# Output stage: eight-deep x and gate buffers carved from retired regions, early staging of the last projection quarter, and a split final piece

A Trainium2 kernel in raw Bass for eight cores, reviewed for correctness before it was run.

## The reference

~~~python
import numpy as np
import jax
import jax.numpy as jnp
def _softmax(x, axis=-1):
    return jax.nn.softmax(x, axis=axis)
def _gelu(x):
    return jax.nn.gelu(x, approximate=True)
def _silu(x):
    return jax.nn.silu(x)
def _sigmoid(x):
    return jax.nn.sigmoid(x)
def _layernorm(x, axis=-1, eps=1e-5):
    m = jnp.mean(x, axis=axis, keepdims=True)
    v = jnp.var(x, axis=axis, keepdims=True)
    return (x - m) / jnp.sqrt(v + eps)
def _scatter_add(tgt, idx, src, axis=0):
    return tgt.at[idx].add(src)
def _segment_sum(src, seg, n):
    return jax.ops.segment_sum(src, seg, n)
kernel_name = 'mk_recurrent_d1_jaxref_4096_7d1c74'
def setup_inputs(seed: int = 0):
    np.random.seed(seed)
    _w = jnp.asarray
    def _L0_attn_setup():
        import jax, jax.numpy as jnp
        import numpy as np
        from jax import lax
        BLOCK_LEN = 128
        NEG_INF = -1000000000.0
        key = jax.random.key(seed)
        ks = jax.random.split(key, 8)
        N, L, Dm = (2, 8192, 4096)
        W, H, dh = (1024, 16, 64)
        s = lambda fan: 1.0 / np.sqrt(fan)
        return {'inputs': jax.random.normal(ks[0], (N, L, Dm), jnp.float32), 'conv_w': jax.random.normal(ks[1], (3, Dm, 3 * W), jnp.float32) * s(3 * Dm), 'conv_b': jnp.zeros((3 * W,), jnp.float32), 'wq': jax.random.normal(ks[2], (W, H, dh), jnp.float32) * s(W), 'bq': jnp.zeros((H, dh), jnp.float32), 'wk': jax.random.normal(ks[3], (W, H, dh), jnp.float32) * s(W), 'bk': jnp.zeros((H, dh), jnp.float32), 'wv': jax.random.normal(ks[4], (W, H, dh), jnp.float32) * s(W), 'bv': jnp.zeros((H, dh), jnp.float32), 'wo': jax.random.normal(ks[5], (H, dh, W), jnp.float32) * s(H * dh), 'bo': jnp.zeros((W,), jnp.float32), 'proj_w': jax.random.normal(ks[6], (W, Dm), jnp.float32) * s(W), 'proj_b': jnp.zeros((Dm,), jnp.float32)}
    _L0_attn_in = _L0_attn_setup()
    def _L0_ffn_setup():
        import jax, jax.numpy as jnp
        import numpy as np
        K_TOP = 8
        key = jax.random.key(seed)
        k1, k2, k3 = jax.random.split(key, 3)
        B, S, H, E = (4, 4096, 4096, 64)
        hidden_states = jax.random.normal(k1, (B, S, H), dtype=jnp.float32)
        router_weight = jax.random.normal(k2, (E, H), dtype=jnp.float32)
        router_bias = jnp.zeros((E,), dtype=jnp.float32)
        expert_bias = jax.random.normal(k3, (E, H), dtype=jnp.float32) * 0.1
        return {'hidden_states': hidden_states, 'router_weight': router_weight, 'router_bias': router_bias, 'expert_bias': expert_bias}
    _L0_ffn_in = _L0_ffn_setup()
    _d = {
        "L0_attn_inputs": _L0_attn_in["inputs"],
        "L0_attn_conv_w": _L0_attn_in["conv_w"],
        "L0_attn_conv_b": _L0_attn_in["conv_b"],
        "L0_attn_wq": _L0_attn_in["wq"],
        "L0_attn_bq": _L0_attn_in["bq"],
        "L0_attn_wk": _L0_attn_in["wk"],
        "L0_attn_bk": _L0_attn_in["bk"],
        "L0_attn_wv": _L0_attn_in["wv"],
        "L0_attn_bv": _L0_attn_in["bv"],
        "L0_attn_wo": _L0_attn_in["wo"],
        "L0_attn_bo": _L0_attn_in["bo"],
        "L0_attn_proj_w": _L0_attn_in["proj_w"],
        "L0_attn_proj_b": _L0_attn_in["proj_b"],
        "L0_ffn_router_weight": _L0_ffn_in["router_weight"],
        "L0_ffn_router_bias": _L0_ffn_in["router_bias"],
        "L0_ffn_expert_bias": _L0_ffn_in["expert_bias"],
    }
    _x0 = _d["L0_attn_inputs"]
    _d["L0_attn_inputs"] = jax.random.normal(jax.random.fold_in(jax.random.key(seed), 1), (2, 4096, 4096), dtype=_x0.dtype)
    del _x0
    return _d
def reference(L0_attn_inputs, L0_attn_conv_w, L0_attn_conv_b, L0_attn_wq, L0_attn_bq, L0_attn_wk, L0_attn_bk, L0_attn_wv, L0_attn_bv, L0_attn_wo, L0_attn_bo, L0_attn_proj_w, L0_attn_proj_b, L0_ffn_router_weight, L0_ffn_router_bias, L0_ffn_expert_bias):
    def _L0_attn_ref(inputs, conv_w, conv_b, wq, bq, wk, bk, wv, bv, wo, bo, proj_w, proj_b):
        import jax, jax.numpy as jnp
        import numpy as np
        from jax import lax
        BLOCK_LEN = 128
        NEG_INF = -1000000000.0
        N, L, Dm = inputs.shape
        x = lax.conv_general_dilated(inputs, conv_w, window_strides=(1,), padding='SAME', dimension_numbers=('NWC', 'WIO', 'NWC')) + conv_b
        q, k, v = jnp.split(x, 3, axis=-1)
        W_ = q.shape[-1]
        nb = L // BLOCK_LEN
        q = q.reshape(N * nb, BLOCK_LEN, W_)
        k = k.reshape(N * nb, BLOCK_LEN, W_)
        v = v.reshape(N * nb, BLOCK_LEN, W_)
        dh = wq.shape[-1]
        qh = jnp.einsum('btd,dhe->bthe', q, wq) + bq
        kh = jnp.einsum('btd,dhe->bthe', k, wk) + bk
        vh = jnp.einsum('btd,dhe->bthe', v, wv) + bv
        scale = 1.0 / jnp.sqrt(jnp.asarray(dh, qh.dtype))
        scores = jnp.einsum('bqhe,bkhe->bhqk', qh * scale, kh)
        causal = jnp.tril(jnp.ones((BLOCK_LEN, BLOCK_LEN), bool))
        scores = jnp.where(causal, scores, NEG_INF)
        p = jax.nn.softmax(scores, axis=-1)
        o = jnp.einsum('bhqk,bkhe->bqhe', p, vh)
        o = jnp.einsum('bqhe,hed->bqd', o, wo) + bo
        o = o.reshape(N, L, W_)
        return o @ proj_w + proj_b
    def _L0_ffn_ref(hidden_states, router_weight, router_bias, expert_bias):
        import jax, jax.numpy as jnp
        import numpy as np
        K_TOP = 8
        B, S, H = hidden_states.shape
        E = router_weight.shape[0]
        T = B * S
        flat = hidden_states.reshape(T, H)
        logits = jnp.einsum('th,eh->te', flat, router_weight) + router_bias
        scores = jax.nn.softmax(logits, axis=-1)
        topk_w, topk_idx = jax.lax.top_k(scores, K_TOP)
        w_sum = topk_w.sum(axis=-1, keepdims=True)
        w_dense = jnp.zeros((T, E), dtype=scores.dtype).at[jnp.arange(T)[:, None], topk_idx].add(topk_w)
        bias_mix = jnp.einsum('te,eh->th', w_dense, expert_bias)
        out = flat * w_sum + bias_mix
        return out.reshape(B, S, H)
    x = L0_attn_inputs
    xn = _layernorm(x, axis=-1)
    s = _L0_attn_ref(xn, L0_attn_conv_w, L0_attn_conv_b, L0_attn_wq, L0_attn_bq, L0_attn_wk, L0_attn_bk, L0_attn_wv, L0_attn_bv, L0_attn_wo, L0_attn_bo, L0_attn_proj_w, L0_attn_proj_b)
    g = _silu(_L0_ffn_ref(xn, L0_ffn_router_weight, L0_ffn_router_bias, L0_ffn_expert_bias))
    x = x + s * g
    return x
~~~

## The kernel before

This version passed the check below.

~~~python
import contextlib
import numpy as np
import concourse.bass as bass
import concourse.mybir as mybir
from concourse.bass_utils import run_bass_kernel_spmd
F32 = mybir.dt.float32
BF16 = mybir.dt.bfloat16
AF = mybir.ActivationFunctionType
ALU = mybir.AluOpType
AX = mybir.AxisListType
D = 4096
NCH = 32
EPS = 1e-5
NF = 3
NU = 3
LOOK = 2
UNITS = 8
B_V = 0
B_F = 131072
B_U = B_F + NF * 6144
B_CV = B_U + NU * 4096
CVR = 8
B_KH = B_CV + CVR * 2048
B_TA = B_KH + 16384
B_TB = B_TA + 2048
B_PB = B_TB + 2048
B_PT = B_PB + 2048
B_QR = B_PT + 2048
AL_BYTES = B_QR + 2048
class Sem:
    def __init__(self, es, nc, name):
        self.h = es.enter_context(nc.semaphore(name))
        self.n = 0
class Eng:
    def __init__(self, sem):
        self.sem = sem
        self.ops = []
        self.got = {}
    def wait(self, *toks):
        for t in toks:
            if t is None:
                continue
            s, v = t
            if self.got.get(s.h.name, 0) >= v:
                continue
            self.got[s.h.name] = v
            self.ops.append(lambda e, s=s, v=v: e.wait_ge(s.h, v))
    def do(self, f, *toks, tok=False):
        self.wait(*toks)
        if not tok:
            self.ops.append(f)
            return None
        self.sem.n += 1
        self.ops.append(lambda e: f(e).then_inc(self.sem.h, 1))
        return (self.sem, self.sem.n)
    def dma(self, sem, out, in_, *toks):
        self.wait(*toks)
        sem.n += 16
        self.ops.append(lambda e: e.dma_start(out=out, in_=in_).then_inc(sem.h, 16))
        return (sem, sem.n)
    def run(self, e):
        for f in self.ops:
            f(e)
def build_program():
    nc = bass.Bass("TRN2", target_bir_lowering=False)
    def din(name, shape):
        return nc.dram_tensor(name, shape, F32, kind="ExternalInput").ap()
    d_x = din("x", [8, 128, D])
    d_xe = din("xe", [4, D])
    d_cw = din("cw", [24, 8, 128, 1536])
    d_wq = din("wq", [8, 128, 1024])
    d_wk = din("wk", [8, 128, 1024])
    d_wv = din("wv", [1024, 1024])
    d_wo = din("wo", [1024, 1024])
    d_pw = din("pw", [1024, D])
    d_rw = din("rw", [128, 2048])
    d_eb = din("eb", [64, D])
    d_cb = din("cbT", [128, 24])
    d_bq = din("bqT", [128, 8])
    d_bk = din("bkT", [128, 8])
    d_bv = din("bvT", [128, 8])
    d_bo = din("boT", [128, 8])
    d_pb = din("pb", [32, 128])
    d_rb = din("rbT", [128, 1])
    d_i128 = din("i128", [128, 128])
    d_mask4 = din("mask4", [128, 512])
    d_ones = din("ones2", [64, 128])
    d_out = nc.dram_tensor("out", [8, 128, D], F32, kind="ExternalOutput").ap()
    def dint(name, shape):
        return nc.dram_tensor(name, shape, BF16, kind="Internal").ap()
    d_qh = dint("qhs", [128, 8192])
    d_pt = dint("pts", [16, 128, 1024])
    d_pbs = nc.dram_tensor("pbs", [2, 32, 128], BF16, kind="Internal").ap()
    with contextlib.ExitStack() as es:
        def sb(name, shape, dt):
            return es.enter_context(nc.sbuf_tensor(name, shape, dt))
        t_i128 = sb("tI128", [128, 128], BF16)
        t_i128f = sb("tI128f", [128, 128], F32)
        t_mask4 = sb("tMask4", [128, 512], BF16)
        t_ones = sb("tOnes", [128, 128], BF16)
        t_pb = sb("tPb", [32, 128], F32)
        t_pbh = sb("tPbh", [32, 128], BF16)
        t_pbl = sb("tPbl", [32, 128], BF16)
        t_cbT = sb("tCbT", [128, 24], F32)
        t_bqT = sb("tBqT", [128, 8], F32)
        t_bkT = sb("tBkT", [128, 8], F32)
        t_bvT = sb("tBvT", [128, 8], F32)
        t_boT = sb("tBoT", [128, 8], F32)
        t_rbT = sb("tRbT", [128, 1], F32)
        t_mv = sb("tMv", [128, 18], F32)
        t_sd = sb("tSd", [128, 9], F32)
        t_rh = sb("tRh", [128, 9], F32)
        t_nmh = sb("tNmh", [128, 9], F32)
        t_eps = sb("tEps", [128, 1], F32)
        t_wsum = sb("tWsum", [128, 8], F32)
        t_sc = sb("tSc", [128, 8], F32)
        t_scb = sb("tScb", [128, 8], F32)
        t_wmT = sb("tWmT", [64, 1024], BF16)
        t_edge = sb("tEdge", [128, 128], F32)
        t_nm = sb("tNm", [128, 32], F32)
        t_rs = sb("tRs", [128, 32], F32)
        t_rr = sb("tRr", [128, 32], F32)
        AL = sb("AL", [128, AL_BYTES // 2], BF16)
        PS = es.enter_context(nc.psum_tensor("PS", [128, 4096], F32))
        def bfv(off, cols, parts=128):
            return AL[0:parts, off // 2:off // 2 + cols]
        def f32v(off, cols, parts=128):
            return AL[0:parts, off // 2:off // 2 + 2 * cols].bitcast(F32)
        def bank(b, n=1):
            return PS[:, 512 * b:512 * (b + n)]
        xn = f32v(B_V, 8 * D).rearrange("p (j f) -> p j f", j=8)
        vreg = bfv(B_V, 65536).rearrange("p (j c f) -> p j c f", j=8, c=NCH)
        fsl = [f32v(B_F + 6144 * i, 1536).rearrange("p (t f) -> p t f", t=3) for i in range(NF)]
        fq = [f32v(B_F + 6144 * i, 1024) for i in range(NF)]
        usl = [bfv(B_U + 4096 * i, 2048).rearrange("p (v c f) -> p v c f", v=4, c=4) for i in range(NU)]
        uq = [bfv(B_U + 4096 * i, 1024) for i in range(NU)]
        cvr = [bfv(B_CV + 2048 * i, 1024) for i in range(CVR)]
        kh = bfv(B_KH, 8192).rearrange("p (c t) -> p c t", c=8)
        ta = f32v(B_TA, 512)
        tb = f32v(B_TB, 512)
        xe = f32v(B_F, D, 4)
        rwT = f32v(B_CV, 2048).rearrange("p (c e) -> p c e", c=NCH)
        stats = f32v(B_CV + 8192, 9 * 48)
        esb = [f32v(B_KH + 4128 * i, 516).rearrange("p (c f) -> p c f", c=2) for i in range(3)]
        osb = [f32v(B_KH + 4128 * i + 2064, 516).rearrange("p (c f) -> p c f", c=2) for i in range(3)]
        lgT = f32v(B_KH, 512)
        lgt = f32v(B_KH + 4096, 512)
        t8a = f32v(B_KH + 6144, 64)
        nm8 = f32v(B_KH + 6400, 8)
        rs8 = f32v(B_KH + 6432, 8)
        ts8 = f32v(B_KH + 6464, 8)
        def vslice(c0, n):
            return [vreg[:, j, c0:c0 + n, :].rearrange("p c f -> p (c f)") for j in range(8)]
        wvb = [kh[:, c, :] for c in range(8)]
        oT = vslice(0, 4)
        wob = vslice(4, 4)
        ptl = [vreg[:, n // 2, 8 + 4 * (n % 2):12 + 4 * (n % 2), :].rearrange("p c f -> p (c f)")
               for n in range(16)]
        vh = vslice(16, 4)
        pwx = vslice(20, 12)
        pwb = [[z[:, 1024 * i:1024 * i + 1024] for z in pwx] for i in range(3)] + [wvb]
        ao = cvr
        pbf = bfv(B_PB, 1024)
        pts = bfv(B_PT, 1024)
        qr = [bfv(B_QR + 1024 * i, 512).rearrange("p (q t) -> p q t", q=4) for i in range(2)]
        ebv = bfv(B_U, D, 64)
        pbhl = AL[64:128, B_U // 2:B_U // 2 + D]
        stg = [f32v(B_F + 4096 * i, 1024) for i in range(4)]
        xg = [vreg[:, 4 + i, 8:16, :].rearrange("p c f -> p (c f)").bitcast(F32) for i in range(4)]
        gw = [vreg[:, i, 8:16, :].rearrange("p c f -> p (c f)").bitcast(F32) for i in range(4)]
        sem = {}
        def S(name):
            if name not in sem:
                sem[name] = Sem(es, nc, name)
            return sem[name]
        PE, DV, AC, GP, SY = (Eng(S(n)) for n in ("cPE", "cDV", "cAC", "cGP", "cSY"))
        def mm(out, lhsT, rhs, start, stop, *toks, tok=False, skip=False):
            return PE.do(lambda e: e.matmul(out, lhsT, rhs, start=start, stop=stop,
                                            skip_group_check=skip), *toks, tok=tok)
        def tr(out, in_, ident, *toks, tok=False):
            return PE.do(lambda e: e.transpose(out, in_, ident), *toks, tok=tok)
        def tt(eng, out, a, b, op, *toks, tok=True):
            return eng.do(lambda e: e.tensor_tensor(out, a, b, op), *toks, tok=tok)
        def act(out, in_, func, *toks, bias=0.0, scale=1.0, accum=None, tok=True):
            if accum is None:
                return AC.do(lambda e: e.activation(out, in_, func, bias=bias, scale=scale),
                             *toks, tok=tok)
            return AC.do(lambda e: e.activation(out, in_, func, bias=bias, scale=scale,
                                                accum_out=accum), *toks, tok=tok)
        k_xe = SY.dma(S("sXE"), xe, d_xe)
        VP = (3, 1, 2, 0)
        SLOT = (0, 2, 1, 3, 4, 6, 5, 7)
        HALF = ((0, 4, 1, 5), (2, 6, 3, 7))
        def xt(j):
            return xn[:, SLOT[j], :]
        k_x = [None] * 8
        for hf in range(2):
            for j in HALF[hf]:
                k_x[j] = [SY.dma(S(f"sX{j}{q}"), xt(j)[:, 2048 * q:2048 * q + 2048],
                                 d_x[j][:, 2048 * q:2048 * q + 2048]) for q in range(2)]
            if hf == 0:
                k_rw = SY.dma(S("sRW"), rwT.rearrange("p c e -> p (c e)"), d_rw)
        k_i128f = AC.dma(S("sC0"), t_i128f[:], d_i128)
        for t, d in ((t_cbT, d_cb), (t_bqT, d_bq), (t_bkT, d_bk),
                     (t_bvT, d_bv), (t_boT, d_bo), (t_rbT, d_rb), (t_pb, d_pb)):
            AC.dma(S("sC1"), t[:], d)
        k_c1 = (S("sC1"), S("sC1").n)
        for t, d in ((t_i128[:], d_i128), (t_mask4[:], d_mask4), (t_ones[64:128, :], d_ones)):
            GP.dma(S("sC2"), t, d)
        k_c2 = (S("sC2"), S("sC2").n)
        k_eps = DV.do(lambda e: e.memset(t_eps[:], 4.0 * EPS), tok=True)
        def ln_stats(j, src, rows, loads, c0, c1):
            s0 = 48 * j
            k = None
            for c in range(c0, c1):
                k = DV.do(lambda e, c=c: e.bn_stats(stats[rows, s0 + 6 * c:s0 + 6 * c + 6],
                                                    src[rows, 512 * c:512 * c + 512]),
                          loads[c * len(loads) // 8], tok=(c == 7))
            return k
        def ln_agg(j, rows, k):
            s0 = 48 * j
            return DV.do(lambda e: e.bn_aggr(t_mv[rows, 2 * j:2 * j + 2], stats[rows, s0:s0 + 48]),
                         k, tok=True)
        def ln_root(j, rows, k):
            return act(t_sd[rows, j:j + 1], t_mv[rows, 2 * j + 1:2 * j + 2], AF.Sqrt, k, k_eps,
                       bias=t_eps[rows, :], scale=4.0)
        def ln_var(j, rows, k):
            return ln_root(j, rows, ln_agg(j, rows, k))
        def ln_coef(j, rows, k):
            k = DV.do(lambda e: e.reciprocal(t_rh[rows, j:j + 1], t_sd[rows, j:j + 1]), k, tok=True)
            return DV.do(lambda e: e.tensor_scalar(t_nmh[rows, j:j + 1], t_mv[rows, 2 * j:2 * j + 1],
                                                   t_rh[rows, j:j + 1], -1.0, ALU.mult, ALU.mult),
                         k, tok=True)
        def ln_apply(j, src, rows, k, n, qs=None):
            w = D // n
            out = []
            for q in range(n) if qs is None else qs:
                sl = src[rows, w * q:w * q + w]
                out.append(act(sl, sl, AF.Identity, k, bias=t_nmh[rows, j:j + 1],
                               scale=t_rh[rows, j:j + 1]))
            return out
        r4 = slice(0, 4)
        k = ln_var(8, r4, ln_stats(8, xe, r4, [k_xe], 0, 8))
        k_xen = ln_apply(8, xe, r4, ln_coef(8, r4, k), 1)[0]
        ed = PS[:, 0:128].rearrange("p (c s) -> p c s", c=NCH)
        for c in range(NCH):
            k_ed = tr(ed[:, c, :], xe[0:4, 128 * c:128 * c + 128], t_i128f[0:4, 0:4],
                      k_xen, k_i128f, tok=(c == NCH - 1))
        all_r = slice(0, 128)
        k_xn = [None] * 8
        k_co = [None] * 8
        k_sd = None
        def coef(j):
            k_co[j] = ln_coef(j, all_r, k_sd)
        def apply(j, qs):
            k_xn[j] = (k_xn[j] or []) + ln_apply(j, xt(j), all_r, k_co[j], 4, qs)
        for i, j in enumerate(HALF[0]):
            ln_stats(j, xt(j), all_r, k_x[j], 0, 2)
            if i:
                coef(HALF[0][i - 1])
                apply(HALF[0][i - 1], range(4))
            k_sd = ln_var(j, all_r, ln_stats(j, xt(j), all_r, k_x[j], 2, 8))
            if i == 1:
                k_edge = act(t_edge[:], PS[:, 0:128], AF.Identity, k_ed)
        coef(HALF[0][3])
        apply(HALF[0][3], [0])
        W_AT = {30: 0, 34: 1, 38: 2, 42: 3, 53: 4, 55: 5, 57: 6, 59: 7}
        stream = []
        ui = []
        nu = 0
        slot = -1000
        for p in range(24):
            for g in range(UNITS):
                if g == 2 and p in (8, 16):
                    stream += [("q" if p == 8 else "k", 0, i) for i in range(UNITS)]
                    slot = 0 if p == 16 else slot
                if slot in W_AT:
                    stream.append(("w", 0, W_AT[slot]))
                stream.append(("conv", p, g))
                slot += 1
        for kind, _, _ in stream:
            ui.append(nu % NU)
            nu += kind != "w"
        f_free = [[k_ed] for _ in range(NF)]
        u_free = [None] * NU
        tb_free = [None]
        u_ready = [None] * len(stream)
        def prep(n):
            if n >= len(stream):
                return
            kind, p, g = stream[n]
            f, u = n % NF, ui[n]
            if kind == "conv":
                k = SY.dma(S(f"sF{f}"), fsl[f].rearrange("p t f -> p (t f)"), d_cw[p, g], *f_free[f])
                us = usl[u].rearrange("p v c f -> p v (c f)")
                k1 = act(us[:, 0::3, :], fsl[f][:, 0::2, :], AF.Copy, k, u_free[u], scale=2.0)
                st = tb
                k2 = tt(DV, st, fsl[f][:, 0, :], fsl[f][:, 2, :], ALU.add, k, tb_free[0])
                tt(DV, us[:, 1, :], st, fsl[f][:, 1, :], ALU.add, k2, u_free[u], tok=False)
                k3 = tt(DV, us[:, 2, :], st, fsl[f][:, 1, :], ALU.subtract)
                f_free[f] = [k1, k3]
                tb_free[0] = k3
                u_ready[n] = [k1, k3]
            elif kind == "w":
                k = SY.dma(S(f"sF{f}"), fq[f], d_wv[128 * g:128 * g + 128, :], *f_free[f])
                rd["wv"] = GP.do(lambda e: e.tensor_copy(wvb[g], fq[f]), k, a[7 if g < 4 else 15]["s0"],
                                 a[7 if g < 4 else 15]["s1"], tok=True)
                f_free[f] = [rd["wv"]]
            else:
                src = d_wq if kind == "q" else d_wk
                k = SY.dma(S(f"sF{f}"), fq[f], src[g], *f_free[f])
                k1 = DV.do(lambda e: e.tensor_copy(uq[u], fq[f]), k, u_free[u], tok=True)
                f_free[f] = [k1]
                u_ready[n] = [k1]
        drip = []
        def dripped(n):
            for _ in range(n):
                if drip:
                    drip.pop(0)()
        p_lg = bank(4)
        k_v = [None] * NCH
        k_rt = None
        k_eo = [None, None]
        eo_free = [[], [], []]
        rd = {}
        def h2(a):
            return a.rearrange("p (h f) -> p h f", h=2)
        b_free = [None] * 4
        k_m = [None] * 4
        def conv0(n, cc):
            _, p, g = stream[n]
            u = ui[n]
            c = 4 * g + cc
            PE.wait(*u_ready[n])
            PE.wait(*k_v[c])
            for v in (1, 2, 0, 3):
                k_m[v] = mm(h2(bank(v)), usl[u][:, v, cc, :], vreg[:, 2 * VP[v]:2 * VP[v] + 2, c, :],
                            c == 0, c == NCH - 1, tok=(cc == 3 and (v == 3 or g == UNITS - 1)))
            if cc == 3:
                u_free[u] = k_m[3]
        def conv_unit(n):
            _, p, g = stream[n]
            u = ui[n]
            PE.wait(*u_ready[n])
            for v in (1, 2, 0, 3):
                if g == 0:
                    PE.wait(b_free[v])
                for cc in range(4):
                    k_m[v] = mm(h2(bank(v)), usl[u][:, v, cc, :],
                                vreg[:, 2 * VP[v]:2 * VP[v] + 2, 4 * g + cc, :],
                                g == 0 and cc == 0, g == UNITS - 1 and cc == 3,
                                tok=(cc == 3 and (v == 3 or g == UNITS - 1)))
            u_free[u] = k_m[3]
            return k_m[3]
        ring = [[], [], []]
        rn = 0
        edge = t_edge[:].rearrange("p (c s) -> p c s", s=4)
        n_stat = 0
        agg = [None] * 8
        sq = [None] * 8
        late_act = {}
        late_dve = {}
        for i in range(12):
            late_act.setdefault(13 + i, []).append((HALF[1][i % 4], i // 4 + 1))
        items = [(hf, i) for hf in range(2) for i in range(16)]
        PE.wait(k_edge)
        for st_ in range(len(items) + 2):
            if st_ < len(items):
                hf, i = items[st_]
                e = st_ % 3
                cs = (2 * i, 2 * i + 1)
                bE, bO = bank(5 + rn % 3), bank(5 + (rn + 1) % 3)
                PE.wait(*ring[rn % 3])
                for cc in range(2):
                    for t in range(2):
                        j = 2 * hf + t
                        k_te = tr(bE[:, 256 * cc + 128 * t:256 * cc + 128 * t + 128],
                                  xt(j)[:, 128 * cs[cc]:128 * cs[cc] + 128], t_i128f[:],
                                  k_xn[j][cs[cc] // 8], tok=(cc == 1 and t == 1))
                PE.wait(*ring[(rn + 1) % 3])
                for cc in range(2):
                    for t in range(2):
                        j = 4 + 2 * hf + t
                        k_to = tr(bO[:, 256 * cc + 128 * t:256 * cc + 128 * t + 128],
                                  xt(j)[:, 128 * cs[cc]:128 * cs[cc] + 128], t_i128f[:],
                                  k_xn[j][cs[cc] // 8], tok=(cc == 1 and t == 1))
                def cc2(z):
                    return z.rearrange("p (c f) -> p c f", c=2)
                def vout(v):
                    return vreg[:, 2 * VP[v] + hf, cs[0]:cs[0] + 2, :]
                E0, E1 = esb[e][:, :, 0:256], esb[e][:, :, 1:257]
                O0, O1 = osb[e][:, :, 0:256], osb[e][:, :, 1:257]
                k_ec = act(E0, cc2(bE), AF.Copy, k_te, *eo_free[e])
                k_oc = act(O1, cc2(bO), AF.Copy, k_to)
                GP.do(lambda g, e=e, a=cs[0], s=2 * hf + 1: g.tensor_copy(
                    esb[e][:, :, 256:257], edge[:, a:a + 2, s:s + 1]), k_edge, *eo_free[e])
                k_p = GP.do(lambda g, e=e, a=cs[0], s=2 * hf: g.tensor_copy(
                    osb[e][:, :, 0:1], edge[:, a:a + 2, s:s + 1]), tok=True)
                k_v3 = tt(DV, vout(3), cc2(bE), E1, ALU.subtract, k_ec, k_p)
                k_v0 = tt(GP, vout(0), O0, O1, ALU.subtract, k_ec, k_oc, k_p)
                tt(DV, vout(1), E0, cc2(bO), ALU.add, k_oc, tok=False)
                k_v2 = tt(DV, vout(2), cc2(bO), E0, ALU.subtract)
                ring[rn % 3] = [k_v3]
                ring[(rn + 1) % 3] = [k_v2]
                rn += 2
                for c in cs:
                    k_v[c] = (k_v2, k_v0)
                k_eo[st_ % 2] = (k_ec, k_oc)
                if hf == 0 and i < 3:
                    apply(HALF[0][3], [i + 1])
                for j, what in late_act.get(st_, ()):
                    if what == "root":
                        k_sd = ln_root(j, all_r, agg[j])
                        sq[j] = k_sd
                    else:
                        apply(j, [what])
                for _ in range(3):
                    if n_stat < 32:
                        j, c = HALF[1][n_stat // 8], n_stat % 8
                        k = ln_stats(j, xt(j), all_r, k_x[j], c, c + 1)
                        if c == 7:
                            agg[j] = ln_agg(j, all_r, k)
                            late_act.setdefault(st_ + 1, []).append((j, "root"))
                            late_dve[st_ + 1] = j
                            late_act.setdefault(st_ + 2, []).append((j, 0))
                        n_stat += 1
                if st_ in late_dve:
                    k_co[late_dve[st_]] = ln_coef(late_dve[st_], all_r, sq[late_dve[st_]])
                if st_ in (13, 15):
                    prep((st_ - 13) // 2)
            q = st_ - 1
            if 0 <= q < len(items):
                hf, i = items[q]
                e = q % 3
                for cc in range(2):
                    c = 2 * i + cc
                    mm(p_lg[0:64, 256 * hf:256 * hf + 256], rwT[:, c, :], esb[e][:, cc, 0:256],
                       c == 0, c == NCH - 1, *k_eo[q % 2], k_rw, skip=True)
                    k_rt = mm(p_lg[64:128, 256 * hf:256 * hf + 256], rwT[:, c, :], osb[e][:, cc, 1:257],
                              c == 0, c == NCH - 1, tok=(cc == 1), skip=True)
                eo_free[e] = [*k_v[2 * i], k_rt]
            q = st_ - 2
            if q >= 16:
                i = items[q][1]
                if i % 2 == 0:
                    prep(i // 2 + LOOK)
                conv0(i // 2, 2 * (i % 2))
                conv0(i // 2, 2 * (i % 2) + 1)
        n_done = UNITS
        k = act(t_pbh[:], t_pb[:], AF.Copy, k_c1)
        k = tt(DV, t_pbl[:], t_pb[:], t_pbh[:], ALU.subtract, k)
        SY.dma(S("sPB"), d_pbs[0], t_pbh[:], k)
        k_pbs = SY.dma(S("sPB"), d_pbs[1], t_pbl[:])
        k_lgfree = DV.do(lambda e: e.tensor_scalar(lgT, p_lg, 2.0, t_rbT[:], ALU.mult, ALU.add),
                         k_rt, *k_v[NCH - 1], tok=True)
        lgt3 = lgt.rearrange("p (j f) -> p j f", j=8)
        t8a3 = t8a.rearrange("p (j k) -> p j k", j=8)
        def each(f, n, *toks):
            k = None
            for j in range(n):
                k = DV.do(lambda e, j=j: f(e, j), *toks, tok=(j == n - 1))
            return k
        def router_pe1(pb_):
            k = None
            for j in range(4):
                k = tr(pb_[:, 128 * j:128 * j + 128], lgT[:, 128 * j:128 * j + 128],
                       t_i128f[:], k_lgfree, tok=(j == 3))
            rd["k"] = DV.do(lambda e: e.tensor_copy(
                lgt.rearrange("p (e j f) -> p j e f", e=2, j=4),
                pb_.rearrange("p (j e f) -> p j e f", e=2, j=4)), k, tok=True)
            return rd["k"]
        def r_max():
            rd["k"] = DV.do(lambda e: e.reduce_max(nm8, lgt3, axis=AX.X, negate=True), rd["k"], tok=True)
        def r_sub():
            rd["k"] = each(lambda e, j: e.tensor_scalar(lgt3[:, j, :], lgt3[:, j, :],
                                                        nm8[:, j:j + 1], None, ALU.add), 8, rd["k"])
        def r_exp():
            rd["k"] = act(lgt, lgt, AF.Exp, rd["k"])
        def r_top():
            rd["k"] = each(lambda e, j: e.max(t8a3[:, j, :], lgt3[:, j, :]), 8, rd["k"])
        def r_sum():
            DV.do(lambda e: e.reduce_sum(ts8, t8a3, axis=AX.X), rd["k"])
            k = DV.do(lambda e: e.reduce_sum(rs8, lgt3, axis=AX.X), tok=True)
            rd["k"] = DV.do(lambda e: e.reciprocal(rs8, rs8), k, tok=True)
        def r_keep():
            k = tt(DV, t_wsum[:], ts8, rs8, ALU.mult, rd["k"])
            k = DV.do(lambda e: e.scalar_tensor_tensor(t_sc[:], t_wsum[:], 2.0, t_rh[:, 0:8],
                                                       ALU.mult, ALU.mult), k, tok=True)
            k = tt(DV, t_scb[:], t_sc[:], t_mv[:, 0:16:2], ALU.mult, k)
            rd["sc"] = DV.do(lambda e: e.tensor_scalar(t_scb[:], t_scb[:], -1.0, None, ALU.mult),
                             k, tok=True)
            rd["k"] = each(lambda e, j: e.scalar_tensor_tensor(
                lgt3[:, j, :], lgt3[:, j, :], t8a[:, 8 * j + 7:8 * j + 8], lgt3[:, j, :],
                ALU.is_ge, ALU.mult), 8)
        def r_norm():
            rd["k"] = each(lambda e, j: e.tensor_scalar(lgt3[:, j, :], lgt3[:, j, :],
                                                        rs8[:, j:j + 1], None, ALU.mult), 8, rd["k"])
        def router_pe2(pa, pb_):
            k = None
            for j in range(8):
                dst = (pa, pb_)[j // 4][0:64, 128 * (j % 4):128 * (j % 4) + 128]
                k = tr(dst, lgt3[:, j, :], t_i128f[:], rd["k"], tok=(j % 4 == 3))
                if j % 4 == 3:
                    h = j // 4
                    rd["wm"] = DV.do(lambda e, h=h, b_=(pa, pb_)[h]: e.tensor_copy(
                        t_wmT[:, 512 * h:512 * h + 512], b_[0:64, :]), k, tok=True)
            return rd["wm"]
        cv_tok = {}
        cv_free = [k_rt] * CVR
        def b8(z):
            return z.rearrange("p (b t) -> p b t", b=8)
        def eo(z, e):
            return z.rearrange("p (b e t) -> p b e t", b=8, e=2)[:, :, e, :]
        def evac(p):
            i = p % CVR
            ka = act(ta, bank(1), AF.Identity, k_m[1], cv_tok.get(p - 1), bias=t_cbT[:, p:p + 1])
            kb = tt(DV, tb, bank(2), ta, ALU.add, k_m[2], ka, tb_free[0])
            kd = tt(DV, ta, ta, bank(2), ALU.subtract)
            k0 = tt(DV, eo(cvr[i], 0), b8(bank(0)), b8(tb), ALU.add, k_m[0], kb, cv_free[i])
            k3 = tt(DV, eo(cvr[i], 1), b8(ta), b8(bank(3)), ALU.subtract, k_m[3], kd)
            b_free[:] = [k0, ka, kd, k3]
            cv_tok[p] = k3
            tb_free[0] = k0
        def proj_unit(n, kind, g, cv0):
            u = ui[n]
            pr = 4 + 2 * (g % 2)
            PE.wait(*u_ready[n])
            PE.wait(pj_free[g % 2])
            k = None
            for kc in range(8):
                for h in range(2):
                    k = mm(bank(pr + h), uq[u][:, 128 * kc:128 * kc + 128],
                           cvr[(cv0 + kc) % CVR][:, 512 * h:512 * h + 512],
                           kc == 0, kc == 7, cv_tok[cv0 + kc], tok=(kc == 7 and h == 1))
            u_free[u] = k
            bias, sc = (t_bqT, 0.125) if kind == "q" else (t_bkT, 1.0)
            for h in range(2):
                ke = act(kh[:, g, 512 * h:512 * h + 512], bank(pr + h), AF.Identity, k, kh_free[0],
                         k_bq, bias=bias[:, g:g + 1], scale=sc)
            pj_free[g % 2] = ke
            for kc in range(8):
                cv_free[(cv0 + kc) % CVR] = k
            return ke
        k_bq = DV.do(lambda e: e.tensor_scalar(t_bqT[:], t_bqT[:], 0.125, None, ALU.mult),
                     k_c1, tok=True)
        kh_free = [None]
        def blk2(a, b):
            return a[:, 128 * b:128 * b + 128]
        bS = [bank(4), bank(5)]
        bS2 = bank(4, 2)
        bT = bank(6).bitcast(BF16)
        NHB = 16
        a = [dict() for _ in range(NHB)]
        s_at = [1 + 33 * n // 10 for n in range(NHB)]
        at = {}
        kq_ld = [None] * (NHB + 2)
        def q_load(n):
            if n < NHB:
                h, b = divmod(n, 8)
                src = d_qh.rearrange("p (c t) -> p c t", c=8)[:, 4 * h:4 * h + 4,
                                                              128 * b:128 * b + 128]
                kq_ld[n] = GP.dma(S(f"sQR{n % 2}"), qr[n % 2], src, k_qsp,
                                  a[n - 2]["s1"] if n >= 2 else None)
        def at_s(n):
            h, b = divmod(n, 8)
            if n == 0:
                PE.wait(k_kh, k_c2)
            else:
                PE.wait(a[n - 1]["nrm"])
            PE.wait(kq_ld[n])
            for par in range(2):
                mm(bS[par], t_i128[:], t_mask4[:], True, False)
            for q in range(4):
                for par in range(2):
                    rows = slice(64 * par, 64 * par + 64)
                    a[n][f"s{par}"] = mm(bS[par][:, 128 * q:128 * q + 128], qr[n % 2][rows, q, :],
                                         blk2(kh[:, 4 * h + q, :], b)[rows], False, q == 3,
                                         tok=(q == 3))
            q_load(n + 2)
        def at_max(n):
            for par in range(2):
                o = 16 * (n % 2) + 4 * par
                a[n][f"max{par}"] = DV.do(lambda e, par=par, o=o: e.reduce_max(
                    t_nm[:, o:o + 4], bS[par].rearrange("p (q t) -> p q t", q=4),
                    axis=AX.X, negate=True), a[n][f"s{par}"], tok=True)
        def at_exp(n, par):
            for q in range(4):
                o = 16 * (n % 2) + 4 * par + q
                z = bS[par][:, 128 * q:128 * q + 128]
                a[n]["exp"] = act(z, z, AF.Exp, a[n][f"max{par}"], bias=t_nm[:, o:o + 1],
                                  accum=t_rs[:, o:o + 1], tok=(q == 3))
        def at_nrm(n):
            o = 16 * (n % 2)
            k = DV.do(lambda e: e.reciprocal(t_rr[:, o:o + 8], t_rs[:, o:o + 8]), a[n]["exp"], tok=True)
            if n >= 1:
                DV.wait(a[n - 1]["t"])
            a[n]["nrm"] = tt(DV, pbf.rearrange("p (q t) -> p q t", q=8),
                             bS2.rearrange("p (q t) -> p q t", q=8),
                             t_rr[:, o:o + 8].unsqueeze(2).to_broadcast([128, 8, 128]), ALU.mult, k)
        def at_t(n):
            PE.wait(a[n]["nrm"])
            if n >= 1:
                PE.wait(a[n - 1]["pts"])
            for z in range(8):
                a[n]["t"] = tr(bT[:, 128 * z:128 * z + 128], pbf[:, 128 * z:128 * z + 128],
                               t_i128[:], tok=(z == 7))
        def at_pts(n):
            if n >= 1:
                AC.wait(a[n - 1]["sp"])
            a[n]["pts"] = act(pts, bT, AF.Copy, a[n]["t"])
            a[n]["sp"] = GP.dma(S("sPS"), d_pt[n], pts, a[n]["pts"])
        def side_pe(slot):
            for n in range(NHB):
                if s_at[n] + 3 == slot:
                    at_t(n)
            for n in range(NHB):
                if s_at[n] == slot:
                    at_s(n)
        def side_rest(slot):
            for n in range(NHB):
                if s_at[n] + 3 == slot:
                    at_pts(n)
                if s_at[n] + 1 == slot:
                    at_exp(n, 1)
                    at_nrm(n)
                if s_at[n] == slot:
                    at_max(n)
                    at_exp(n, 0)
        evac(0)
        k_unit23 = []
        slot = None
        PE.wait(k_lgfree)
        for n in range(UNITS, len(stream)):
            kind, p, g = stream[n]
            prep(n + LOOK)
            if kind == "conv":
                if g == 1:
                    if p == 1:
                        router_pe1(bank(5))
                        drip.extend([r_max, r_sub, r_exp, r_top, r_sum, r_keep, r_norm])
                    if p == 3:
                        router_pe2(bank(6), bank(7))
                dripped(1)
                if slot is not None:
                    side_pe(slot)
                k = conv_unit(n)
                if p == 23:
                    k_unit23.append(k)
                if slot is not None:
                    side_rest(slot)
                    slot += 1
                if g == UNITS - 1:
                    evac(p)
            elif kind != "w":
                if g == 0:
                    kh_free[0] = rd["wm"] if kind == "q" else k_qsp
                    pj_free = [rd["wm"], rd["wm"]]
                k_kh = proj_unit(n, kind, g, 0 if kind == "q" else 8)
                if g == UNITS - 1:
                    if kind == "q":
                        k_qsp = GP.dma(S("sQS"), d_qh, kh.rearrange("p c t -> p (c t)"), k_kh)
                        q_load(0)
                        q_load(1)
                    else:
                        slot = 0
        k_pt = [SY.dma(S(f"sPT{n}"), ptl[n], d_pt[n], k_unit23[3], a[n]["sp"]) for n in range(NHB)]
        st_n = [0]
        st_free = [f_free[0] + f_free[1] + f_free[2]] * 4
        def staged(eng, dst, src, *toks):
            i = st_n[0] % 4
            st_n[0] += 1
            rows = slice(0, dst.shape[0])
            k = SY.dma(S(f"sST{i}"), stg[i][rows, :], src, *st_free[i])
            if eng is AC:
                k = act(dst, stg[i][rows, :], AF.Copy, k, *toks)
            else:
                k = eng.do(lambda e: e.tensor_copy(dst, stg[i][rows, :]), k, *toks, tok=True)
            st_free[i] = [k]
            return k
        def stage_pw(eng, i, kc, *toks):
            return staged(eng, pwb[i][kc], d_pw[128 * kc:128 * kc + 128, 1024 * i:1024 * i + 1024], *toks)
        for kc in range(8):
            k_wo = staged(GP, wob[kc], d_wo[128 * kc:128 * kc + 128, :], k_unit23[1])
        k_z = DV.do(lambda e: e.memset(pbhl, 0.0), k_unit23[7], tok=True)
        k_pwl = [None] * 4
        for kc in range(8):
            k_pwl[0] = stage_pw(GP, 0, kc, k_unit23[7])
        for i in range(2):
            k_pb = SY.dma(S("sPB2"), pbhl[i:i + 1, :],
                          d_pbs[i].rearrange("(o a) b -> o (a b)", o=1), k_pbs, k_z)
        PE.wait(a[NHB - 1]["nrm"], a[NHB - 1]["pts"], rd["wv"])
        vfree = [(), ()]
        k_vh = []
        def values(b):
            pr = 4 + 2 * (b % 2)
            PE.wait(*vfree[b % 2])
            for h in range(2):
                for kc in range(8):
                    k = mm(bank(pr + h), blk2(cvr[kc], b), wvb[kc][:, 512 * h:512 * h + 512],
                           kc == 0, kc == 7, cv_tok[16 + kc], tok=(kc == 7))
                if h == 0:
                    ke0 = act(vh[b][:, 0:512], bank(pr), AF.Copy, k)
                else:
                    ke1 = DV.do(lambda e: e.tensor_copy(vh[b][:, 512:1024], bank(pr + 1)), k, tok=True)
            vfree[b % 2] = (ke0, ke1)
            k_vh.append((ke0, ke1))
            return k
        def at_pv(n):
            h, b = divmod(n, 8)
            dst = bank(h)
            PE.wait(k_pt[n], k_vh[b][h])
            PE.wait(*(b_free if b == 0 else [a[n - 1]["o"]]))
            for q in range(4):
                for par in range(2):
                    hd = 2 * (4 * h + q) + par
                    z = 512 * par + 128 * q
                    k = mm(dst[64 * par:64 * par + 64, 128 * q:128 * q + 128],
                           vh[b][:, 64 * hd:64 * hd + 64], ptl[n][:, z:z + 128],
                           True, True, tok=(q == 3 and par == 1), skip=True)
            a[n]["pv"] = k
            bias = t_bvT[:, 4 * h:4 * h + 4].unsqueeze(2).to_broadcast([128, 4, 128])
            out = vreg[:, 4 * h:4 * h + 4, 0:4, :].rearrange("p j c f -> p j (c f)")
            a[n]["o"] = tt(DV, out[:, :, 128 * b:128 * b + 128], dst.rearrange("p (j t) -> p j t", j=4),
                           bias, ALU.add, k, k_unit23[7])
        k_ao = {}
        w_free = [None, None]
        def wo_group(G):
            PE.wait(a[4 * G + 3]["o"], a[4 * G + 11]["o"], k_wo)
            for c in range(8):
                dst = bank(2 + c % 2)
                PE.wait(w_free[c % 2])
                for kc in range(8):
                    k = mm(dst, wob[kc][:, 128 * c:128 * c + 128], oT[kc][:, 512 * G:512 * G + 512],
                           kc == 0, kc == 7, tok=(kc == 7))
                out = ao[c].rearrange("p (e k t) -> p k e t", e=2, k=8)[:, 4 * G:4 * G + 4]
                src = dst.rearrange("p (k e t) -> p k e t", k=4, e=2)
                w_free[c % 2] = DV.do(lambda e, out=out, src=src, c=c: e.tensor_scalar(
                    out, src, t_boT[:, c:c + 1], None, ALU.add), k, k_vpe, tok=True)
            k_ao[G] = (w_free[0], w_free[1])
        for b in range(8):
            k_vpe = values(b)
            if b:
                at_pv(b - 1)
                at_pv(b + 7)
        for i in range(4):
            k_eb = staged(AC, ebv[:, 1024 * i:1024 * i + 1024], d_eb[:, 1024 * i:1024 * i + 1024])
        for kc in range(8):
            k_pwl[1] = stage_pw(AC, 1, kc, k_unit23[7])
        for kc in range(8):
            k_pwl[2] = stage_pw(AC, 2, kc)
        wo_group(0)
        at_pv(7)
        at_pv(15)
        wo_group(1)
        last = a[NHB - 1]
        NM = 32
        NX = 4
        def piece(m):
            i, r = divmod(m, 8)
            return r // 2 + 4 * (r % 2), i
        x_tok = [None] * NM
        z_tok = [None] * NM
        g_tok = [None] * NM
        s_tok = [None] * NM
        m_tok = [None] * NM
        o_tok = [None] * NM
        w_tok = [None] * NM
        def load(m):
            if m < NM:
                t, i = piece(m)
                w = (o_tok[m - NX],) if m >= NX else (last["pv"],)
                x_tok[m] = SY.dma(S(f"sXG{m % NX}"), xg[m % NX],
                                  d_x[t][:, 1024 * i:1024 * i + 1024], *w)
        def finish(m):
            t, ci = piece(m)
            i = m % 4
            m_tok[m] = tt(DV, gw[i], bank(4 * (m % 2), 2), gw[i], ALU.mult, g_tok[m], s_tok[m])
            o_tok[m] = tt(GP, gw[i], gw[i], xg[i], ALU.add, m_tok[m], x_tok[m])
            load(m + NX)
            w_tok[m] = SY.dma(S(f"sOUT{i}"), d_out[t][:, 1024 * ci:1024 * ci + 1024], gw[i], o_tok[m])
        for m in range(NX):
            load(m)
        PE.wait(last["o"], a[7]["o"], *vfree[0], *vfree[1], k_eb, k_pb)
        DV.wait(last["pv"], rd["sc"])
        for m in range(NM):
            t, ci = piece(m)
            i = m % 4
            sb0 = 4 * (m % 2)
            if m >= 2:
                PE.wait(z_tok[m - 2], m_tok[m - 2])
            PE.wait(*k_ao[0], *k_ao[1], k_pwl[ci])
            for h in range(2):
                c0 = 1024 * ci + 512 * h
                kg = mm(bank(sb0 + 2 + h), t_wmT[:, 128 * t:128 * t + 128], ebv[:, c0:c0 + 512],
                        True, True, tok=(h == 1))
                mm(bank(sb0 + h), t_ones[64:128, :], pbhl[:, c0:c0 + 512], True, False)
            for h in range(2):
                for kc in range(8):
                    s_tok[m] = mm(bank(sb0 + h), ao[kc][:, 128 * t:128 * t + 128],
                                  pwb[ci][kc][:, 512 * h:512 * h + 512], False, kc == 7,
                                  tok=(h == 1 and kc == 7))
            z_tok[m] = DV.do(lambda e, i=i, t=t, sb0=sb0: e.scalar_tensor_tensor(
                gw[i], xg[i], t_sc[:, t:t + 1], bank(sb0 + 2, 2), ALU.mult, ALU.add),
                x_tok[m], kg, w_tok[m - 4] if m >= 4 else None, tok=True)
            g_tok[m] = act(gw[i], gw[i], AF.Silu, z_tok[m], bias=t_scb[:, t:t + 1])
            if m < 8:
                k_pwl[3] = stage_pw(AC, 3, m, k_vpe)
            if m >= 1:
                finish(m - 1)
        finish(NM - 1)
        SY.wait(*w_tok[NM - 4:])
        with nc.Block() as blk:
            blk.sync(SY.run)
            blk.gpsimd(GP.run)
            blk.tensor(PE.run)
            blk.vector(DV.run)
            blk.scalar(AC.run)
    return nc
def _prep(inputs):
    f32 = np.float32
    def arr(name):
        return np.asarray(inputs[name], f32)
    def cont(z):
        return np.ascontiguousarray(z)
    x = arr("L0_attn_inputs").reshape(8192, D)
    cw = cont(arr("L0_attn_conv_w").reshape(3, 8, 4, 128, 24, 128).transpose(4, 1, 3, 0, 2, 5)
              .reshape(24, 8, 128, 1536))
    def heads(name):
        return cont(arr(name).reshape(8, 128, 8, 128).transpose(2, 1, 0, 3).reshape(8, 128, 1024))
    pos = np.concatenate([2 * np.arange(64), 2 * np.arange(64) + 1])
    m1 = np.where(pos[None, :] <= pos[:, None], f32(0.0), f32(-1e9)).astype(f32)
    common = dict(
        cw=cw, wq=heads("L0_attn_wq"), wk=heads("L0_attn_wk"),
        wv=cont(arr("L0_attn_wv").reshape(1024, 1024)),
        wo=cont(arr("L0_attn_wo").reshape(1024, 1024)),
        pw=cont(arr("L0_attn_proj_w")),
        rw=cont(arr("L0_ffn_router_weight").reshape(64, 32, 128).transpose(2, 1, 0).reshape(128, 2048)),
        eb=cont(arr("L0_ffn_expert_bias")),
        cbT=cont(arr("L0_attn_conv_b").reshape(24, 128).T),
        bqT=cont(arr("L0_attn_bq").reshape(8, 128).T),
        bkT=cont(arr("L0_attn_bk").reshape(8, 128).T),
        bvT=cont(arr("L0_attn_bv").reshape(8, 128).T),
        boT=cont(arr("L0_attn_bo").reshape(8, 128).T),
        pb=cont(arr("L0_attn_proj_b").reshape(32, 128)),
        rbT=cont(np.tile(arr("L0_ffn_router_bias").reshape(64, 1), (2, 1))),
        i128=np.eye(128, dtype=f32),
        mask4=cont(np.concatenate([m1] * 4, axis=1)),
        ones2=cont(np.repeat((np.arange(64) < 2).astype(f32)[:, None], 128, axis=1)),
    )
    zrow = np.zeros((1, D), f32)
    maps = []
    for c in range(8):
        lo = c * 1024
        xs = x[lo:lo + 1024]
        left = zrow if lo % 4096 == 0 else x[lo - 1:lo]
        right = zrow if (lo + 1024) % 4096 == 0 else x[lo + 1024:lo + 1025]
        m = dict(common)
        m["x"] = cont(np.concatenate([xs[0::2], xs[1::2]], 0).reshape(8, 128, D))
        m["xe"] = cont(np.concatenate([left, xs[512:513], xs[511:512], right], 0))
        maps.append(m)
    return maps
def kernel(**inputs):
    maps = _prep(inputs)
    nc = build_program()
    res = run_bass_kernel_spmd(nc, maps, core_ids=list(range(8)))
    out = np.empty((8, 1024, D), np.float32)
    for c, r in enumerate(res.results):
        y = np.asarray(r["out"]).reshape(1024, D)
        out[c, 0::2] = y[:512]
        out[c, 1::2] = y[512:]
    return out.reshape(2, 4096, D)
~~~

## The change

The final loop over 32 output pieces gets eight `xg`/`gw` buffers instead of four, so x loads and output stores run further ahead of the compute. The four new pairs reuse the space of `wob` and `vh` once attention is done. The last quarter of the projection weight is loaded by `load3` and cast by `cast3` at spaced points, instead of one load and cast per piece in the first eight. The last piece is finished and stored in two halves to shorten the tail.

~~~diff
--- before.py
+++ after.py
@@ -165,10 +165,16 @@
         qr = [bfv(B_QR + 1024 * i, 512).rearrange("p (q t) -> p q t", q=4) for i in range(2)]
         ebv = bfv(B_U, D, 64)
         pbhl = AL[64:128, B_U // 2:B_U // 2 + D]
         stg = [f32v(B_F + 4096 * i, 1024) for i in range(4)]
-        xg = [vreg[:, 4 + i, 8:16, :].rearrange("p c f -> p (c f)").bitcast(F32) for i in range(4)]
-        gw = [vreg[:, i, 8:16, :].rearrange("p c f -> p (c f)").bitcast(F32) for i in range(4)]
+        def two(z):
+            return z.rearrange("p (h f) -> p h f", h=2)
+        def whole(j):
+            return two(vreg[:, j, 8:16, :].rearrange("p c f -> p (c f)").bitcast(F32))
+        def split(i, c0):
+            return vreg[:, 2 * i:2 * i + 2, c0:c0 + 4, :].rearrange("p j c f -> p j (c f)").bitcast(F32)
+        gw = [whole(i) for i in range(4)] + [split(i, 16) for i in range(4)]
+        xg = [whole(4 + i) for i in range(4)] + [split(i, 4) for i in range(4)]
         sem = {}
         def S(name):
             if name not in sem:
                 sem[name] = Sem(es, nc, name)
@@ -675,8 +681,9 @@
                 k = act(dst, stg[i][rows, :], AF.Copy, k, *toks)
             else:
                 k = eng.do(lambda e: e.tensor_copy(dst, stg[i][rows, :]), k, *toks, tok=True)
             st_free[i] = [k]
+            rd["wope"] = k
             return k
         def stage_pw(eng, i, kc, *toks):
             return staged(eng, pwb[i][kc], d_pw[128 * kc:128 * kc + 128, 1024 * i:1024 * i + 1024], *toks)
         for kc in range(8):
@@ -753,9 +760,9 @@
         at_pv(15)
         wo_group(1)
         last = a[NHB - 1]
         NM = 32
-        NX = 4
+        NX = 8
         def piece(m):
             i, r = divmod(m, 8)
             return r // 2 + 4 * (r % 2), i
         x_tok = [None] * NM
@@ -764,28 +771,51 @@
         s_tok = [None] * NM
         m_tok = [None] * NM
         o_tok = [None] * NM
         w_tok = [None] * NM
+        k_wope = rd["wope"]
         def load(m):
             if m < NM:
                 t, i = piece(m)
-                w = (o_tok[m - NX],) if m >= NX else (last["pv"],)
+                w = o_tok[m - NX] if m >= NX else last["pv"] if m < 4 else k_wope
                 x_tok[m] = SY.dma(S(f"sXG{m % NX}"), xg[m % NX],
-                                  d_x[t][:, 1024 * i:1024 * i + 1024], *w)
+                                  two(d_x[t][:, 1024 * i:1024 * i + 1024]), w)
+        def bank2(b):
+            return two(bank(b, 2))
         def finish(m):
             t, ci = piece(m)
-            i = m % 4
-            m_tok[m] = tt(DV, gw[i], bank(4 * (m % 2), 2), gw[i], ALU.mult, g_tok[m], s_tok[m])
-            o_tok[m] = tt(GP, gw[i], gw[i], xg[i], ALU.add, m_tok[m], x_tok[m])
-            load(m + NX)
-            w_tok[m] = SY.dma(S(f"sOUT{i}"), d_out[t][:, 1024 * ci:1024 * ci + 1024], gw[i], o_tok[m])
+            i = m % NX
+            dst = two(d_out[t][:, 1024 * ci:1024 * ci + 1024])
+            if m < NM - 1:
+                m_tok[m] = tt(DV, gw[i], bank2(4 * (m % 2)), gw[i], ALU.mult, g_tok[m], s_tok[m])
+                o_tok[m] = tt(GP, gw[i], gw[i], xg[i], ALU.add, m_tok[m], x_tok[m])
+                load(m + NX)
+                w_tok[m] = SY.dma(S(f"sOUT{i}"), dst, gw[i], o_tok[m])
+            else:
+                for h in range(2):
+                    k = tt(DV, gw[i][:, h, :], bank(4 * (m % 2) + h), gw[i][:, h, :], ALU.mult,
+                           g_tok[m], s_half[h])
+                    k = tt(DV, gw[i][:, h, :], gw[i][:, h, :], xg[i][:, h, :], ALU.add, k)
+                    w_last.append(SY.dma(S(f"sLAST{h}"), dst[:, h, :], gw[i][:, h, :], k))
+        s_half = [None, None]
+        w_last = []
+        k_st3 = [None] * 8
+        def load3(k):
+            if k < 8:
+                k_st3[k] = SY.dma(S(f"sST{k % 4}"), stg[k % 4],
+                                  d_pw[128 * k:128 * k + 128, 3072:4096], *st_free[k % 4])
+        def cast3(k):
+            k_pwl[3] = act(pwb[3][k], stg[k % 4], AF.Copy, k_st3[k], k_vpe)
+            st_free[k % 4] = [k_pwl[3]]
         for m in range(NX):
             load(m)
+            if m < 4:
+                load3(m)
         PE.wait(last["o"], a[7]["o"], *vfree[0], *vfree[1], k_eb, k_pb)
         DV.wait(last["pv"], rd["sc"])
         for m in range(NM):
             t, ci = piece(m)
-            i = m % 4
+            i = m % NX
             sb0 = 4 * (m % 2)
             if m >= 2:
                 PE.wait(z_tok[m - 2], m_tok[m - 2])
             PE.wait(*k_ao[0], *k_ao[1], k_pwl[ci])
@@ -797,19 +827,21 @@
             for h in range(2):
                 for kc in range(8):
                     s_tok[m] = mm(bank(sb0 + h), ao[kc][:, 128 * t:128 * t + 128],
                                   pwb[ci][kc][:, 512 * h:512 * h + 512], False, kc == 7,
-                                  tok=(h == 1 and kc == 7))
+                                  tok=(kc == 7))
+                s_half[h] = s_tok[m]
             z_tok[m] = DV.do(lambda e, i=i, t=t, sb0=sb0: e.scalar_tensor_tensor(
-                gw[i], xg[i], t_sc[:, t:t + 1], bank(sb0 + 2, 2), ALU.mult, ALU.add),
-                x_tok[m], kg, w_tok[m - 4] if m >= 4 else None, tok=True)
+                gw[i], xg[i], t_sc[:, t:t + 1], bank2(sb0 + 2), ALU.mult, ALU.add),
+                x_tok[m], kg, w_tok[m - NX] if m >= NX else None, tok=True)
             g_tok[m] = act(gw[i], gw[i], AF.Silu, z_tok[m], bias=t_scb[:, t:t + 1])
-            if m < 8:
-                k_pwl[3] = stage_pw(AC, 3, m, k_vpe)
             if m >= 1:
                 finish(m - 1)
+            if m in range(2, 18, 2):
+                cast3(m // 2 - 1)
+                load3(m // 2 + 3)
         finish(NM - 1)
-        SY.wait(*w_tok[NM - 4:])
+        SY.wait(*w_tok[NM - NX:NM - 1], *w_last)
         with nc.Block() as blk:
             blk.sync(SY.run)
             blk.gpsimd(GP.run)
             blk.tensor(PE.run)
~~~

## The check

The check is the build for the chip, then a run in the instruction-level simulator with its race detector on. The run must end, and the outputs must be finite and agree with the reference within bounds. The ways it can end:

A. it passes
B. a data race: two accesses to the same memory (SBUF, PSUM or DRAM) that nothing orders, a PSUM bank conflict among them
C. a semaphore race: a wait that different increments can meet, or an increment or clear that is not ordered with a wait and can change what the wait sees
D. deadlock or hang: instructions wait on each other for ever, whether the build finds the cycle, the simulator stops, or the run times out
E. NaN or inf turns up in an output or on the way
F. wrong values: finite, but they differ from the reference by more than the check allows
G. a read of memory that was never written or still holds another tile's data, or an access out of bounds
H. the build refuses the kernel: no space, an operand or instruction that the hardware rules do not allow, or a check of the builder such as low-precision accumulation
I. the chip stops the program with an error

## The review, before the run

**New buffers.** Each `j` of `vreg` holds 32 chunks of 256 bf16.
- `gw[4+i] = split(i, 16)` covers rows `2i, 2i+1`, chunks 16–19, which is exactly `vh[2i], vh[2i+1]`.
- `xg[4+i] = split(i, 4)` covers chunks 4–7 of the same rows, which is exactly `wob[2i], wob[2i+1]`.
- Both are [128, 2, 512] in f32 and match `bank2` and `two(d_x…)`. Only the bitcast of a strided 3-D view is new, and its element counts and strides divide evenly.

**`gw[4..7]` over `vh`.** The last readers are the `at_pv` matmuls. `DV.wait(last["pv"], rd["sc"])` precedes the first `z_tok`, and `at_pv(15)` is the last of them in PE order. Safe.

**`xg[4..7]` over `wob` (least trusted).** The last readers are the matmuls of `wo_group(1)`, `mm(dst, wob[kc]…)`. The writer is the SY DMA in `load(4..7)`, which waits for `k_wope = rd["wope"]`.
- That entry is assigned only inside `staged`, beside `st_free[i] = [k]`, so it holds the most recent staging cast.
- The last `staged` call before `k_wope` is read is `k_pwl[2] = stage_pw(AC, 2, kc)` with kc = 7. It is a ScalarE copy, placed ahead of `wo_group(0)`, and it depends on no `wo_group` matmul.
- `wo_group` never publishes a token for its reads of `wob` to the loads.

Something else on SY could still close the gap, so its queue matters.
- `load(0..3)` wait for `last["pv"]`, the end of `at_pv(15)`. In PE order this follows `wo_group(0)` and precedes `wo_group(1)`, so group 0 is covered.
- `load3(0..3)` wait for `st_free`, which are ScalarE casts.
- Then `load(4)` issues. Nothing SY has waited on follows `wo_group(1)`.
- The later `PE.wait` and `DV.wait` lines hold other engines, not this DMA.

In time, `wo_group(1)` runs 8 × 8 = 64 matmuls of 512 columns, about 14 µs warm, and every `c` rereads all eight `wob` tiles. The eight 512 KiB transfers up to and including `load3(3)` total 4 MiB, roughly 12 µs at HBM rate. `load(4)` can therefore land in `wob[0]` and `wob[1]` while late `c` values still read them. Even with lucky timing the write and the reads are unordered, which a race detector reports.

**GpSimd writes of `wob` against the same loads.** PE waited for `k_wo` before `wo_group(0)`, so `last["pv"]` covers them.

**Buffer reuse in the loop.** `load(m+8)` waits for `o_tok[m]`, which follows the DVE read through `m_tok`. `z_tok[m]` waits for `w_tok[m-8]`. `sXG`, `sOUT` and `sST` each have one DMA in flight at a time.

**Third-quarter staging.** 36 earlier staged calls leave the ring at slot 0, which matches `k % 4`. `cast3(0..7)` run at m = 2, 4 … 16, and `load3(4..7)` at m = 2 … 8. PE needs `k_pwl[3]` at m = 24. `cast3` waits for `k_vpe` before it overwrites `wvb`.

**Deadlock.** SY's `load3(4)` waits for `cast3(0)`, which follows the Silu of piece 2. That needs only `x_tok[2]` and PE and DVE work already released. No cycle.

**Last piece.** `s_half[h]` carries a token for each half because `tok=(kc == 7)`. The first multiply waits for `g_tok`. The adds wait for their own multiply. `SY.wait(*w_tok[24:31], *w_last)` covers the seven whole stores and both halves.

**PSUM.** Banks and the `z_tok[m-2]`, `m_tok[m-2]` guards are unchanged.

**Numerics.** Same arithmetic. The final add only moves from GpSimd to VectorE.

Chances: A 4%, B 89%, C 1%, D 1%, E 1%, F 2%, G 1%, H 1%, I 0%.

Forecast: B.

## The result

The version failed with a data race.

~~~text
RaceCondition: Single-core race (core 0)
WRITE(AL) without proper synchronization with prior op READ(AL) which is PE instruction #4365, but this WRITE is only synchronized with PE instructions through #4364. The current op is SDMA packets on HWDGE queue of SP (qSPDynamicHW) engines 0,1,2,3,4,5,6,7,8,9,10,11,12,13,14,15 (#298 on engine 0).
Prior Instruction I-6421 :  PE Matmult out=[dt.float32@PS_set+1024:[[4096, 128], [1, 512]]] in=[dt.bfloat16@AL_set+512:[[102400, 128], [1, 512]], dt.bfloat16@AL_set+1024:[[102400, 128], [1, 128]]] start_tensor_calc=True stop_tensor_calc=False tile_size=(128, 128) tile_position=(0, 0) 
Current Instruction I-807 :  SP DMACopy out=[dt.float32@AL_set+512:[[51200, 128], [4096, 2], [1, 512]]] in=[dt.float32@x_set+1048576:[[4096, 128], [512, 2], [1, 512]]] queue=qSPDynamicHW mode=Copy oob_is_err=True cce_op=AluOpType.bypass single_packet=False ant_dge_precooked=True  update:S[sXG4]+=16
~~~

## The repair

A later version passed the same check. Against the failing version:

~~~diff
--- before.py
+++ after.py
@@ -682,7 +682,6 @@
             else:
                 k = eng.do(lambda e: e.tensor_copy(dst, stg[i][rows, :]), k, *toks, tok=True)
             st_free[i] = [k]
-            rd["wope"] = k
             return k
         def stage_pw(eng, i, kc, *toks):
             return staged(eng, pwb[i][kc], d_pw[128 * kc:128 * kc + 128, 1024 * i:1024 * i + 1024], *toks)
@@ -744,6 +743,7 @@
                 w_free[c % 2] = DV.do(lambda e, out=out, src=src, c=c: e.tensor_scalar(
                     out, src, t_boT[:, c:c + 1], None, ALU.add), k, k_vpe, tok=True)
             k_ao[G] = (w_free[0], w_free[1])
+            rd["wope"] = k
         for b in range(8):
             k_vpe = values(b)
             if b:
~~~

## Which parts matter

Each of these was run through the same check:

- only the part of the repair at lines 747 to 747 (from `for b in range(8):`) of the failing version: passed the check

## Why

**The fault.** `xg[4..7]` are built by `split(i, 4)`, so they occupy chunks 4–7 of `vreg` rows `2i` and `2i+1`. Those are the bytes of `wob[2i]` and `wob[2i+1]`, which `wo_group` reads as matmul weights. Their first loads, `load(4)` to `load(7)`, wait for `k_wope`, which is `rd["wope"]`.

In the failing version only `staged` sets that entry, just after `st_free[i] = [k]`. There `k` is the token of a staging cast. The last `staged` call before `k_wope = rd["wope"]` is `stage_pw(AC, 2, kc)` with kc = 7, a ScalarE copy placed in the code before `wo_group(0)`. It orders nothing after any read of `wob`.

**How the message arises.** The sync queue issues `load(0)`, `load3(0)` and so on to `load3(3)`, then `load(4)`. The first four loads wait for `last["pv"]`, the token of the last matmul of `at_pv(15)`. In PE order that comes after `wo_group(0)` and directly before `wo_group(1)`. The `load3` calls wait only for casts. So when `load(4)` issues, the queue knows of PE work up to the end of `at_pv(15)` and no further.

The addresses agree with this:
- The write is at f32 element 512, which is bf16 element 1024, with `[4096, 2], [1, 512]`. It covers bf16 elements 1024–2047 of rows 0 and 1, which is `xg[4]`. Its semaphore is `sXG4`. Its source offset 1048576 is 2 × 128 × 4096, and `piece(4)` gives t = 2, i = 0.
- The read is a matmul into PS+1024, which is bank 2. Its moving operand is at 512 and its weights are at 1024. That is `oT[0][:, 512:1024]` with `wob[0][:, 0:128]`: G = 1, c = 0, kc = 0, the first matmul of `wo_group(1)`.

The overlap is on the weight operand. The tool says PE is known through #4364 and the read is #4365, which fits `at_pv(15)` ending and `wo_group(1)` beginning. `load(5)` to `load(7)` use the same token, so they would be equally unordered. The message names only the first pair.

**The repair.** The added `rd["wope"] = k` stands after the c loop of `wo_group`. There `k` is the token of the matmul with c = 7, kc = 7. The second call overwrites the first, so `k_wope` becomes the last matmul of `wo_group(1)`. PE matmuls complete in program order, so by then every read of `wob` is done.

This is a cure, because the DMA now waits for the real last reader. It adds no cycle: `wo_group(1)` needs attention outputs, `k_wo` and VectorE evacuations, and none of these needs loads 4–7. `load3(0)` to `load3(3)` stand ahead of `load(4)` on the queue, so they are not held back; `load3(4)` to `load3(7)` come later on the queue, and `wo_group(1)` needs none of them either.

The run with only that added line passed. Deleting the assignment in `staged` is therefore clean-up: no `staged` call lies between `wo_group(1)` and the read of `rd["wope"]`, so the entry it wrote is already overwritten.

**Not settled.** The evidence does not show whether later trips of c in `wo_group(1)` would have read overwritten bytes. It shows that nothing ordered the write after the named read.

## On a chip

Probably harmful: `load(4)` could put fp32 x data into `wob[0]` and `wob[1]` while later trips of c in `wo_group(1)` still load weights from them, giving wrong attention output. This rests on the code and on the Trainium skill's architecture overview, which calls unsynchronised concurrent access to the same memory a real hazard. How often the timing would hit is not shown by any run.

## The review in hindsight

The review named the fault, the place and the letter. The deciding step was to ask what token `k_wope` really holds, not what its use called for: "It is a ScalarE copy, placed ahead of `wo_group(0)`, and it depends on no `wo_group` matmul."

It then checked whether an earlier wait on the same queue closed the gap by accident. It found that `last["pv"]` covers group 0 but not group 1. The tool's limit, PE known only up to the instruction before the first matmul of `wo_group(1)`, confirms that step.

The time estimate was not needed for the verdict. One slip of wording: the heading "Third-quarter staging" is about index 3, the fourth quarter of the projection weight.

## What to carry to other kernels

When a buffer is laid over a retired region, list the last readers and writers of every byte and check that the token waited on comes from that access or from something that is itself ordered after its completion. A token kept in a shared dictionary must be traced to its last assignment, in the order the builder makes the calls, before it is used; a cast that fills another region and waits for none of the matmuls that read this one says nothing about them. Check also what earlier waits on the same queue cover: here they reached one group of readers and stopped just short of the next.
